# A change to a kernel

A Trainium2 kernel in Tile. Each change is traced through the code before it is run; then its result is given, and at the end why.

## The inputs

The reference program's inputs, by name, type and shape:

~~~text
x: float32 [8, 512, 512]
ctx_2048: float32 [8, 64, 512]
mask_BxS2_ik0: int32 [8, 64]
g_xattn: float32 [1]
g_ffn: float32 [1]
L0_xattn_Wq: float32 [512, 512]
L0_xattn_bq: float32 [512]
L0_xattn_Wk: float32 [512, 512]
L0_xattn_bk: float32 [512]
L0_xattn_Wv: float32 [512, 512]
L0_xattn_bv: float32 [512]
L0_xattn_Wo: float32 [512, 512]
L0_xattn_bo: float32 [512]
L0_xattn_ln_gamma: float32 [512]
L0_xattn_ln_beta: float32 [512]
L0_xattn_residual_scale: float32 []
L0_ffn_gate_w: float32 [2048, 512]
L0_ffn_gate_b: float32 [2048]
L0_ffn_val_w: float32 [2048, 512]
L0_ffn_val_b: float32 [2048]
L0_ffn_out_w: float32 [512, 2048]
L0_ffn_out_b: float32 [512]
~~~

## The kernel

This version passes the check below. Parts that the changes do not touch are left out, as marked.

~~~python
import math
from contextlib import ExitStack
import concourse.bass as bass
import concourse.tile as tile
from concourse import mybir
from concourse.masks import make_identity
from concourse._compat import with_exitstack
F32 = mybir.dt.float32
BF16 = mybir.dt.bfloat16
I32 = mybir.dt.int32
U8 = mybir.dt.uint8
AF = mybir.ActivationFunctionType
ALU = mybir.AluOpType
AX = mybir.AxisListType
P = 128
# ... lines 16 to 19 left out
MAGIC = 12582912.0
# ... lines 21 to 48 left out
):
    nc = tc.nc
    NT, D = x.shape
    T, B = mask.shape
    S = NT // B
    F = gate_w.shape[1]
    NH = 16
    HD = D // NH
    DC = D // P
    FC = F // P
    ST = S // P
    CT = B * T // P
    NW = 512
# ... lines 62 to 67 stand in the diff
    psum = ctx.enter_context(tc.tile_pool(name="psum", bufs=4, space=bass.MemoryType.PSUM))
    psum4 = ctx.enter_context(tc.tile_pool(name="psum4", bufs=4, space=bass.MemoryType.PSUM))
    dram = ctx.enter_context(tc.tile_pool(name="dram", bufs=2, space=bass.MemoryType.DRAM))
    def bank():
        return psum.tile([P, NW], F32, tag="bank", name="bank")
    def bcast(vec, dst):
        nc.sync.dma_start(out=dst, in_=vec.partition_broadcast(P))
    ident = const.tile([P, P], F32, name="ident")
    make_identity(nc, ident)
# ... lines 77 to 80 left out
    magic = const.tile([P, 1], F32, name="magic")
    nc.gpsimd.memset(magic, MAGIC)
    nmagic = const.tile([P, 1], F32, name="nmagic")
    nc.gpsimd.memset(nmagic, -MAGIC)
    kT = const.tile([P, DC, B * T], F32, name="kT")
# ... lines 86 to 88 left out
    cT_in = [work.tile([P, B * T], F32, tag="prob", name="cT_in", bufs=4) for _ in range(DC)]
# ... lines 90 to 97 left out
    xt = {}
    def load_x(b):
        for t in range(b * ST, (b + 1) * ST):
            xt[t] = xpool.tile([P, D], F32, tag="x", name="x", bufs=16)
            nc.sync.dma_start(out=xt[t], in_=x[t * P : (t + 1) * P, :])
    load_x(0)
    mask_i = const.tile([P, B], I32, name="mask_i")
# ... lines 105 to 117 left out
    bet_bc = const.tile([P, D], F32, name="bet_bc")
    bcast(ln_beta, bet_bc)
    bo_bc = const.tile([P, D], F32, name="bo_bc")
    ob_bc = const.tile([P, D], F32, name="ob_bc")
    esc = const.tile([P, B], F32, name="esc")
    esh = const.tile([P, B], F32, name="esh")
    attend_f = const.tile([P, B], F32, name="attend_f")
    most = const.tile([P, B], F32, name="most")
    def constants():
# ... lines 127 to 129 left out
        nc.vector.tensor_scalar(esh, attend_f, 50.0, -50.0, ALU.mult, ALU.add)
        nc.scalar.activation(tg, scal[:, 0:2], AF.Tanh)
        nc.vector.tensor_scalar(rs[:, 0:1], scal[:, 2:3], 0.0, RES_SCALE_MAX, ALU.max, ALU.min)
        nc.vector.tensor_tensor(rs[:, 1:2], rs[:, 0:1], rs[:, 0:1], ALU.mult)
        nc.vector.tensor_scalar(gam_bc, gam_bc, tg[:, 0:1], None, ALU.mult)
        nc.vector.tensor_scalar(bet_bc, bet_bc, tg[:, 0:1], None, ALU.mult)
    def sum_bounds():
        ps = bank()
        nc.tensor.matmul(ps[:, 0:B], ones, attend_f, start=True, stop=True)
        nc.vector.tensor_scalar(most, ps[:, 0:B], 0.5, 1e21, ALU.is_lt, ALU.mult)
        nc.vector.tensor_scalar(most, most, 1e9, None, ALU.add)
    tg = const.tile([P, 2], F32, name="tg")
    rs = const.tile([P, 2], F32, name="rs")
    mvall = const.tile([P, B * ST, 2], F32, name="mvall")
    ksum = const.tile([P, DC], F32, name="ksum")
    nok = const.tile([P, B], F32, name="nok")
    def rsqrt(dst, var, n=1):
        nc.vector.tensor_scalar(dst, var, EPS, None, ALU.add)
        nc.gpsimd.tensor_tensor(dst, dst, mhalf[:, :n], ALU.pow)
    st_ = {}
    def ln1_stats(b):
        mv = work.tile([P, ST, 2], F32, tag="ln1_mv", name="ln1_mv", bufs=2)
        for t in range(ST):
            st = work.tile([P, 6], F32, tag="ln1_st", name="ln1_st", bufs=2)
            nc.vector.bn_stats(st, xt[b * ST + t])
            nc.vector.bn_aggr(mv[:, t, :], st)
# ... lines 156 to 177 stand in the diff
        for c in range(DC):
            nc.tensor.matmul(
                ps, wq_sb[:, c, o * P : (o + 1) * P], hT[:, c, :],
                start=(c == 0), stop=(c == DC - 1),
            )
        qT = work.tile([P, S], F32, tag="qT", name="qT", bufs=DC)
        nc.scalar.activation(qT, ps, AF.Identity, bias=bq_sb[:, o : o + 1])
        st_[b, "qT", o] = qT
    def pair_up(b):
        src = vtok[(b % 2) * T : (b % 2 + 1) * T, b // 2, :].rearrange(
            "p (a e j r d) -> p e r a j d", e=2, j=2, r=2, d=HD
        )
        for q in range(2):
            dst = vx[b % 2][q * T : (q + 1) * T].rearrange("p (a e) j d -> p e a j d", e=2)
            for e in range(2):
                nc.gpsimd.tensor_copy(dst[:, e], src[:, e, q ^ e])
    def scores(b, a, pool, tag, prpool=work, prtag="prob"):
# ... lines 195 to 206 left out
        for ps in banks:
            pr = prpool.tile([P, S], F32, tag=prtag, name=prtag, bufs=4)
            nc.scalar.activation(
                pr, ps, AF.Exp, scale=esc[:, b : b + 1], bias=esh[:, b : b + 1]
# ... lines 211 to 213 left out
    def sums(b, a):
        banks = bank(), bank()
        for q, ps in enumerate(banks):
            for r, pr in enumerate(st_[b, "pr", a]):
                rows = slice(q * T, (q + 1) * T)
                nc.tensor.matmul(
                    ps[r * HD : (r + 1) * HD, :], ones[rows, :HD], pr[rows, :],
                    start=True, stop=True,
                )
        den = work.tile([P, 2, S], F32, tag="den", name="den", bufs=1)
        for q, ps in enumerate(banks):
            nc.scalar.copy(den[:, q, :], ps)
        rows = dram.tile([4, 2 * S], F32, tag="rows", name="rows")
        nc.sync.dma_start(out=rows, in_=den[0:P:HD].rearrange("r q n -> r (q n)"))
        dense = work.tile([P, S // 16], F32, tag="dense", name="dense", bufs=2)
        nc.sync.dma_start(out=dense, in_=rows.rearrange("r (c n) -> (r c) n", n=S // 16))
        st_[b, "dense", a] = dense
    def spread(b, a):
        if a == 0:
            st_[b, "rden"] = work.tile([P, 2, S // 16], F32, tag="rden", name="rden", bufs=2)
        rden = st_[b, "rden"][:, a, :]
        nc.vector.reciprocal(rden, st_[b, "dense", a])
        over = dram.tile([4, 2, S], F32, tag="over", name="over")
        nc.sync.dma_start(
            out=over.rearrange("r q s -> r (q s)").rearrange("r (c n) -> (r c) n", n=S // 16),
            in_=rden,
        )
        R = work.tile([P, 2, S], F32, tag="R", name="R", bufs=1)
        for r in range(4):
            nc.sync.dma_start(
                out=R[r * HD : (r + 1) * HD], in_=over[r].partition_broadcast(HD)
            )
        st_[b, "R", a] = R
    def values(b, a):
        prs, R = st_[b, "pr", a], st_[b, "R", a]
        banks = bank(), bank()
        for e in range(2):
            for r in range(4):
                q = r % 2 ^ e
                rows = slice(q * T, (q + 1) * T)
                nc.tensor.matmul(
                    banks[q][r * HD : (r + 1) * HD, :],
                    vx[b % 2][rows, 2 * a + e, r // 2, :], prs[r][rows, :],
                    start=True, stop=True,
                )
        for q, ps in enumerate(banks):
            cT = work.tile([P, S], F32, tag="cT", name="cT", bufs=DC)
            nc.vector.tensor_tensor(cT, ps, R[:, q, :], ALU.mult)
            st_[b, "cT", 2 * a + q] = cT
    def check_sums(b):
        r = st_[b, "rden"].rearrange("p a n -> p (a n)")
        ok = work.tile([P, 2 * S // 16], F32, tag="ok", name="ok", bufs=1)
        nc.vector.tensor_scalar(ok, r, most[:, b : b + 1], None, ALU.is_le)
        nc.vector.scalar_tensor_tensor(
            ok, r, 2e-22, ok, ALU.is_ge, ALU.mult, accum_out=nok[:, b : b + 1]
        )
    def project_out(b, t):
        mv = mvall[:, b * ST + t, :]
        ps = bank()
        for c in range(DC):
            nc.tensor.matmul(
                ps, st_[b, "cT", c][:, t * P : (t + 1) * P], wo_sb[:, c, :],
                start=(c == 0), stop=(c == DC - 1),
            )
        if t == 0:
            st_[b, "d"] = work.tile([P, ST, D], F32, tag="d", name="d")
        d = st_[b, "d"][:, t, :]
        nc.vector.tensor_tensor(d, ps, bo_bc, ALU.add)
        st = work.tile([P, 6], F32, tag="lnd_st", name="lnd_st", bufs=2)
        nc.vector.bn_stats(st, d)
        nc.vector.bn_aggr(mv, st)
        nc.vector.scalar_tensor_tensor(d, d, mv[:, 0:1], gam_bc, ALU.subtract, ALU.mult)
    def add_delta(b):
        a = work.tile([P, ST], F32, tag="lnd_a", name="lnd_a", bufs=2)
        nc.vector.tensor_scalar(
            a, mvall[:, b * ST : (b + 1) * ST, 1], rs[:, 1:2], None, ALU.mult
        )
        rsqrt(a, a, ST)
        nc.vector.tensor_scalar(a, a, rs[:, 0:1], None, ALU.mult)
        for t in range(ST):
            xs = xt[b * ST + t]
            nc.vector.scalar_tensor_tensor(
                xs, st_[b, "d"][:, t, :], a[:, t : t + 1], xs, ALU.mult, ALU.add
            )
    def verdict():
        chk = work.tile([P, 4], F32, tag="chk", name="chk")
        ok = work.tile([P, B], F32, tag="chk_n", name="chk_n")
        nc.vector.tensor_scalar(ok, nok, DC * 16 - 0.5, None, ALU.is_gt)
        nc.vector.tensor_reduce(chk[:, 0:1], ok, AX.X, ALU.min)
        for i, t in enumerate((mvall.rearrange("p t s -> p (t s)"), ksum)):
            fin = work.tile([P, t.shape[1]], F32, tag=f"fin{i}", name=f"fin{i}")
            nc.vector.tensor_scalar(fin, t, 0.0, 0.0, ALU.mult, ALU.is_equal)
            nc.vector.tensor_reduce(chk[:, i + 1 : i + 2], fin, AX.X, ALU.min)
        nc.vector.tensor_reduce(chk[:, 3:4], chk[:, 0:3], AX.X, ALU.add)
        nc.vector.tensor_scalar(chk[:, 3:4], chk[:, 3:4], 2.5, None, ALU.is_lt)
        ps = bank()
        nc.tensor.matmul(ps[:, 0:1], ones, chk[:, 3:4], start=True, stop=True)
        nc.vector.tensor_copy(bad, ps[:, 0:1])
    FP8 = mybir.dt.float8e4
    weights = {}
    gw = const.tile([P, 3], F32, name="gw")
    unit = const.tile([P, 3], F32, name="unit")
    for name, chunks in (("gate", DC), ("val", DC), ("out", FC)):
        weights[name] = const.tile([P, chunks, F * DC // chunks], FP8, name=f"{name}_tern")
    def ternary_load(name, w, chunks):
        per = chunks // DC
        part = []
        for q in range(DC):
            raw = stage.tile([P, F], F32, tag="wraw", name="wraw", bufs=DC)
# ... lines 323 to 326 left out
            part.append(raw)
        acc = stage.tile([P, DC], F32, tag="acc", name="acc", bufs=2)
        half = stage.tile([P, 3], F32, tag="half", name="half", bufs=2)
        st_[name] = part, half, acc
    def magnitude(name, q):
        part, _, acc = st_[name]
        junk = stage.tile([P, F], FP8, tag="junk", name="junk")
        nc.scalar.activation(
            junk, part[q], AF.Abs, accum_out=acc[:, q : q + 1], saturate=False
        )
    def mean(i, name):
        _, half, acc = st_[name]
        tot = stage.tile([P, 1], F32, tag="tot", name="tot", bufs=2)
        nc.vector.tensor_reduce(tot, acc, AX.X, ALU.add)
        ps = bank()
        nc.tensor.matmul(ps[:, 0:1], ones, tot, start=True, stop=True)
        g = gw[:, i : i + 1]
        nc.vector.tensor_scalar(g, ps[:, 0:1], 1.0 / (F * D), 1e-5, ALU.mult, ALU.max)
        nc.vector.tensor_scalar(half[:, 0:1], g, 0.5, None, ALU.mult)
        nc.vector.tensor_scalar(half[:, 1:2], g, -0.5, None, ALU.mult)
        nc.vector.reciprocal(half[:, 2:3], g)
    def ternary(name, q, rounded):
        part, half, _ = st_[name]
        flat = weights[name].rearrange("p c n -> p (c n)").rearrange("p (q m) -> p q m", q=DC)
        if rounded:
            w = part[q]
            nc.scalar.activation(w, w, AF.Identity, scale=half[:, 2:3], bias=magic)
            nc.scalar.activation(flat[:, q, :], w, AF.Sign, bias=nmagic, saturate=False)
            return
        neg = stage.tile([P, F], BF16, tag="wneg", name="wneg")
        nc.vector.tensor_scalar(neg, part[q], half[:, 1:2], None, ALU.is_lt)
        nc.vector.scalar_tensor_tensor(
            flat[:, q, :], part[q], half[:, 0:1], neg, ALU.is_gt, ALU.subtract, saturate=False
        )
    brow = const.tile([4 * ROWS, 2, NW], BF16, name="brow")
    def bias_load():
        bt = stage.tile([P, 2 * NW], F32, tag="bt", name="bt")
        nc.sync.dma_start(out=bt, in_=gv_rows)
        st_["bt"] = bt
    def bias_rows():
        bt = st_["bt"]
        rg = stage.tile([P, 1], F32, tag="rg", name="rg")
        m3 = stage.tile([P, 3], F32, tag="m3", name="m3")
        for r in range(4):
            rows = slice(r * ROWS, (r + 1) * ROWS)
            nc.vector.reciprocal(rg[rows, :], gw[rows, r % 2 : r % 2 + 1])
        for i in range(3):
            nc.vector.tensor_reduce(
                m3[:, i : i + 1],
                ident.rearrange("p (r k) -> p r k", k=ROWS)[:, :, i : i + 7 : 3],
                AX.XY, ALU.add,
# ... lines 378 to 380 left out
        for i in range(3):
            bp = stage.tile([P, 2 * NW], BF16, tag="wneg", name="bp")
            nc.vector.tensor_copy(bp, bt)
            if i < 2:
                nc.vector.tensor_tensor(bt, bt, bp, ALU.subtract)
            if i == 0:
                nc.vector.tensor_scalar(flat, bp, m3[:, 0:1], None, ALU.mult)
            else:
                nc.vector.scalar_tensor_tensor(
                    flat, bp, m3[:, i : i + 1], flat, ALU.mult, ALU.add
                )
    u = const.tile([P, ST, P], BF16, name="u")
    nc.gpsimd.memset(u, 0.0)
# ... lines 394 to 425 stand in the diff
        ub = fp.tile([P, ST, 3], BF16, tag="ub", name="ub", bufs=2)
        ur = fp.tile([P, ST], F32, tag="ur", name="ur", bufs=2)
        nc.vector.tensor_copy(ub[:, :, 0], s)
        nc.vector.tensor_tensor(ur, s, ub[:, :, 0], ALU.subtract)
        nc.vector.tensor_copy(ub[:, :, 1], ur)
        nc.vector.tensor_tensor(ub[:, :, 2], ur, ub[:, :, 1], ALU.subtract)
        for r in range(4):
            nc.gpsimd.tensor_copy(
                u[:, :, r * ROWS : r * ROWS + 9].rearrange("p g (j i) -> p g j i", i=3),
                ub.unsqueeze(3).to_broadcast([P, ST, 3, 3]),
# ... lines 436 to 445 stand in the diff
        nc.sync.dma_start_transpose(out=xqT, in_=xq)
        st_[b, "xqT", i] = xqT
        st_[b, "h", i] = None
    def ffn_mid(b, i, jj):
        xqT, sgv, uT = st_[b, "xqT", i], *st_[b, "in"][1:]
        if jj == 0:
            st_[b, "h", i] = fp.tile([P, F], F32, tag="h", name="h", bufs=2)
        h = st_[b, "h", i]
        four = [psum4.tile([P, NW], F32, tag="four", name="four") for _ in range(4)]
        for r, ps in enumerate(four):
            rows = slice(r * ROWS, (r + 1) * ROWS)
            nc.tensor.matmul(ps, uT[rows, i, :], brow[rows, jj, :], start=True, stop=False)
        for r, ps in enumerate(four):
            cols = slice((2 * jj + r // 2) * NW, (2 * jj + r // 2 + 1) * NW)
            w = weights["val" if r % 2 else "gate"]
# ... lines 461 to 464 left out
        for k in range(2):
            cols = slice((2 * jj + k) * NW, (2 * jj + k + 1) * NW)
            gate = fp.tile([P, NW], F32, tag="gate", name="gate", bufs=3)
            nc.scalar.activation(gate, four[2 * k], AF.Silu, scale=sgv[:, 0, i : i + 1])
            nc.vector.scalar_tensor_tensor(
                h[:, cols], four[2 * k + 1], sgv[:, 1, i : i + 1], gate, ALU.mult, ALU.mult
            )
    def ffn_quant(b, i):
        h = st_[b, "h", i]
        gx = fp.tile([P, 1], F32, tag="h_g", name="h_g", bufs=4)
        nc.vector.tensor_reduce(gx, h, AX.X, ALU.max, apply_absolute_value=True)
        nc.vector.tensor_scalar(gx, gx, 1e-5, 1.0 / QMAX, ALU.max, ALU.mult)
        s = fp.tile([P, 1], F32, tag="h_s", name="h_s", bufs=4)
# ... lines 478 to 483 stand in the diff
            nc.scalar.activation(h[:, cols], h[:, cols], AF.Identity, scale=s, bias=magic)
            nc.vector.tensor_scalar(hq, h[:, cols], MAGIC, None, ALU.subtract)
# ... lines 486 to 492 stand in the diff
        for c in range(FC):
            hqT = st_[b, "hqT", i, c // (FC // 2)]
            nc.tensor.matmul(
                ps, hqT[:, c % (FC // 2), :], weights["out"][:, c, :],
                start=(c == 0), stop=(c == FC - 1),
            )
        o = fp.tile([P, D], F32, tag="o", name="o", bufs=2)
        nc.vector.scalar_tensor_tensor(o, ps, st_[b, "so", i], xt[t], ALU.mult, ALU.add)
        nc.sync.dma_start(out=out[t * P : (t + 1) * P, :], in_=o)
    staging, fp = ExitStack(), None
    stage = staging.enter_context(tc.tile_pool(name="stage", bufs=1, side="right"))
    ternary_load("gate", gate_w, DC)
# ... lines 505 to 507 left out
    bcast(out_b, ob_bc)
    ln1_stats(0)
    kbanks = [bank() for _ in range(DC)]
    for c in range(DC):
        for o in range(DC):
            nc.tensor.matmul(
                kbanks[o], wk_sb[c][:, o * P : (o + 1) * P], cT_in[c],
                start=(c == 0), stop=(c == DC - 1),
            )
    for o in range(DC):
        nc.scalar.activation(
            kT[:, o, :], kbanks[o], AF.Identity, bias=bk_sb[:, o : o + 1],
# ... lines 520 to 527 stand in the diff
            nc.tensor.matmul(
                ps, cT_in[c][:, t * P : (t + 1) * P], wv_sb[:, c, :],
                start=(c == 0), stop=(c == DC - 1),
            )
        nc.vector.tensor_tensor(vtok[:, t, :], ps, bv_bc, ALU.add)
        magnitude("gate", t)
    for r in range(4):
        src = wo.rearrange("(c g p) n -> g p c n", g=4, p=HD)[r]
        dst = wo_sb[r * HD : (r + 1) * HD]
        if r % 2 == 0:
            nc.sync.dma_start(out=dst, in_=src)
            continue
        for q in range(2):
# ... lines 541 to 710 stand in the diff
    tc: tile.TileContext,
    x: bass.AP,
    cx: bass.AP,
    mask: bass.AP,
    g_xattn: bass.AP,
    g_ffn: bass.AP,
# ... lines 717 to 734 left out
):
    nc = tc.nc
    NT, D = x.shape
    T, B = mask.shape
    S = NT // B
    F = gate_b.shape[0]
    NH = 16
    HD = D // NH
    DC = D // P
    FC = F // P
    ST = S // P
    NTILE = NT // P
    CT = B * T // P
    NW = 512
# ... lines 749 to 751 left out
    const = ctx.enter_context(tc.tile_pool(name="const", bufs=1))
# ... lines 753 to 755 left out
    def bank(dtype=F32):
        return psum.tile([P, NW if dtype == F32 else 2 * NW], dtype, tag="bank", name="bank")
    def bcast(vec, dst):
        nc.sync.dma_start(out=dst, in_=vec.partition_broadcast(P))
    ident = const.tile([P, P], F32, name="ident")
    make_identity(nc, ident)
    ident16 = const.tile([P, P], BF16, name="ident16")
    nc.vector.tensor_copy(ident16, ident)
# ... lines 764 to 768 left out
    xt = [
        x_lo.tile([P, D], F32, tag=f"x{i}", name=f"x{i}") for i in range(N_LO * ST)
    ]
    def load_x(b):
        for t in range(b * ST, (b + 1) * ST):
            nc.sync.dma_start(out=xt[t], in_=x[t * P : (t + 1) * P, :])
    def rsqrt(dst, var, n=1):
        nc.vector.tensor_scalar(dst, var, EPS, None, ALU.add)
        nc.gpsimd.tensor_tensor(dst, dst, mhalf[:, :n], ALU.pow)
    def nan_to_num(dst, src, pool):
        neg = pool.tile([P, D], F32, tag="clean_neg", name="clean_neg")
        fin = pool.tile([P, D], U8, tag="clean_fin", name="clean_fin")
        nc.vector.tensor_scalar(dst, src, FLT_MAX, LIM, ALU.is_gt, ALU.mult)
        nc.vector.tensor_scalar(neg, src, -FLT_MAX, -LIM, ALU.is_lt, ALU.mult)
        nc.vector.tensor_tensor(dst, dst, neg, ALU.add)
        nc.vector.tensor_scalar(fin, src, 0.0, 0.0, ALU.mult, ALU.is_equal)
        nc.vector.copy_predicated(dst, fin, src)
    attn = ExitStack()
    apool = attn.enter_context(tc.tile_pool(name="apool", bufs=1))
    work = attn.enter_context(tc.tile_pool(name="work", bufs=1))
    kT = apool.tile([P, DC, B * T], F32, name="kT")
# ... lines 790 to 809 left out
    mask_i = apool.tile([P, B], I32, name="mask_i")
# ... lines 811 to 823 left out
    bet_bc = apool.tile([P, D], F32, name="bet_bc")
    bcast(ln_beta, bet_bc)
    wo_sb = apool.tile([P, DC, D], F32, name="wo_sb")
    nc.sync.dma_start(out=wo_sb, in_=wo.rearrange("(c p) o -> p c o", p=P))
    hi = apool.tile([P, B], F32, name="hi")
    nc.vector.tensor_copy(hi, mask_i)
    nc.vector.tensor_scalar(hi, hi, 0.5, 2.0 * bound, ALU.is_gt, ALU.mult)
    nc.vector.tensor_scalar(hi, hi, -bound, None, ALU.add)
    tg = const.tile([P, 2], F32, name="tg")
    nc.scalar.activation(tg, scal[:, 0:2], AF.Tanh)
# ... lines 834 to 836 left out
    nc.vector.tensor_scalar(gam_bc, gam_bc, tg[:, 0:1], None, ALU.mult)
    nc.vector.tensor_scalar(bet_bc, bet_bc, tg[:, 0:1], None, ALU.mult)
    def layernorm_stats(src, tag):
        st = work.tile([P, 6], F32, tag=f"{tag}_st", name=f"{tag}_st", bufs=2)
        nc.vector.bn_stats(st, src)
        mv = work.tile([P, 2], F32, tag=f"{tag}_mv", name=f"{tag}_mv", bufs=6)
        nc.vector.bn_aggr(mv, st)
        return mv
    def ln1(b):
        hT = work.tile([P, DC, S], F32, tag="T8", name="hT")
        for t in range(ST):
            src = xt[b * ST + t]
            mv = layernorm_stats(src, "ln1")
            rstd = work.tile([P, 1], F32, tag="ln1_r", name="ln1_r", bufs=4)
            rsqrt(rstd, mv[:, 1:2])
            hs = work.tile([P, D], F32, tag="hs", name="hs", bufs=2)
            nc.vector.tensor_scalar(hs, src, mv[:, 0:1], rstd, ALU.subtract, ALU.mult)
            nc.gpsimd.tensor_tensor(src, src, bet_bc, ALU.add)
            ps = bank()
            for c in range(DC):
                nc.tensor.transpose(ps[:, c * P : (c + 1) * P], hs[:, c * P : (c + 1) * P], ident)
            nc.scalar.copy(
                hT[:, :, t * P : (t + 1) * P], ps.rearrange("p (c t) -> p c t", c=DC)
            )
        return hT
    def queries(hT):
        qT = work.tile([P, DC, S], F32, tag="qT", name="qT")
        for o in range(DC):
            ps = bank()
            for c in range(DC):
                nc.tensor.matmul(
                    ps, wq_sb[:, c, o * P : (o + 1) * P], hT[:, c, :],
                    start=(c == 0), stop=(c == DC - 1),
                )
            raw = work.tile([P, S], F32, tag="raw", name="q_raw", bufs=2)
            nc.scalar.activation(raw, ps, AF.Identity, bias=bq_sb[:, o : o + 1])
            nan_to_num(qT[:, o, :], raw, work)
        return qT
    def pair_up(b):
        for h in range(P // HD):
            rows = slice(h * HD, (h + 1) * HD)
            nc.gpsimd.tensor_copy(
                kp[rows, :, (h % 2) * T : (h % 2 + 1) * T], kT[rows, :, b * T : (b + 1) * T]
            )
        src = vtok[(b % 2) * T : (b % 2 + 1) * T, b // 2, :].rearrange(
            "p (n h d) -> p n h d", h=2, d=HD
        )
        for hh in range(2):
            nc.scalar.copy(vp[hh * T : (hh + 1) * T, :, hh, 0:HD], src[:, :, hh, :])
    def attend(b, qT):
        ctok = work.tile([P, ST, D], F32, tag="ctok", name="ctok")
        for o in range(DC):
            pr = work.tile([P, 2, S], F32, tag="prob", name="prob", bufs=2)
            for j in range(2):
                rows = slice(j * 2 * HD, (j + 1) * 2 * HD)
                ps = bank()
# ... lines 893 to 895 left out
                nc.scalar.activation(pr[:, j, :], sc, AF.Exp, scale=rsqrt_hd)
            for half in range(2):
                ps = bank()
                pc = ps[:, : 4 * 2 * (HD + 1)].rearrange("p (t n d) -> p t n d", t=2, d=HD + 1)
                for i in range(2):
                    t = half * 2 + i
# ... lines 902 to 910 left out
                nc.vector.tensor_tensor(
                    ctok[:, half * 2 : half * 2 + 2, o * P : (o + 1) * P].rearrange(
# ... lines 913 to 919 left out
    def ctx_T(ctok):
        cT = work.tile([P, DC, S], F32, tag="T8", name="cT")
        for t in range(ST):
            ps = bank()
            for c in range(DC):
                nc.tensor.transpose(
                    ps[:, c * P : (c + 1) * P], ctok[:, t, c * P : (c + 1) * P], ident
                )
            nc.scalar.copy(
# ... lines 929 to 931 left out
    def project_out(b, cT):
        for t in range(ST):
            ps = bank()
# ... lines 935 to 940 left out
            nc.vector.tensor_tensor(raw, ps, bo_bc, ALU.add)
            d = work.tile([P, D], F32, tag="d", name="d", bufs=2)
            nan_to_num(d, raw, work)
            mv = layernorm_stats(d, "lnd")
            a = work.tile([P, 1], F32, tag="lnd_a", name="lnd_a", bufs=4)
            nc.vector.tensor_scalar(a, mv[:, 1:2], rs[:, 1:2], None, ALU.mult)
            rsqrt(a, a)
            nc.vector.tensor_scalar(a, a, rs[:, 0:1], None, ALU.mult)
            nc.vector.scalar_tensor_tensor(d, d, mv[:, 0:1], gam_bc, ALU.subtract, ALU.mult)
            xs = xt[b * ST + t]
            nc.vector.scalar_tensor_tensor(xs, d, a, xs, ALU.mult, ALU.add)
    weights = {}
    gw = const.tile([P, 3], F32, name="gw")
    def ternary(i, name, w, chunks):
# ... lines 955 to 958 left out
        part = []
        acc = stage.tile([P, DC], F32, tag="acc", name="acc", bufs=2)
        for q in range(DC):
            raw = stage.tile([P, F], F32, tag="wraw", name="wraw", bufs=DC)
# ... lines 963 to 967 left out
            part.append(raw)
        tot = stage.tile([P, 1], F32, tag="tot", name="tot", bufs=2)
        nc.vector.tensor_reduce(tot, acc, AX.X, ALU.add)
        ps = bank()
        nc.tensor.matmul(ps[:, 0:1], ones, tot, start=True, stop=True)
        g = gw[:, i : i + 1]
        nc.vector.tensor_scalar(g, ps[:, 0:1], 1.0 / (F * D), 1e-5, ALU.mult, ALU.max)
        half = stage.tile([P, 2], F32, tag="half", name="half", bufs=2)
        nc.vector.tensor_scalar(half[:, 0:1], g, 0.5, None, ALU.mult)
        nc.vector.tensor_scalar(half[:, 1:2], g, -0.5, None, ALU.mult)
        for q in range(DC):
            neg = stage.tile([P, F], BF16, tag="wneg", name="wneg", bufs=1)
            nc.vector.tensor_scalar(neg, part[q], half[:, 1:2], None, ALU.is_lt)
            nc.vector.scalar_tensor_tensor(
                flat[:, q, :], part[q], half[:, 0:1], neg, ALU.is_gt, ALU.subtract
# ... lines 983 to 986 left out
    cT = work.tile([P, DC, B * T], F32, tag="T8", name="cxT")
    for c in range(CT):
        ps = bank()
        for i in range(DC):
            nc.tensor.transpose(ps[:, i * P : (i + 1) * P], cat[:, c, i * P : (i + 1) * P], ident)
        nc.scalar.copy(cT[:, :, c * P : (c + 1) * P], ps.rearrange("p (i t) -> p i t", i=DC))
    for o in range(DC):
        ps = bank()
# ... lines 995 to 1000 left out
        nc.scalar.activation(raw, ps, AF.Identity, bias=bk_sb[:, o : o + 1])
        nan_to_num(kT[:, o, :], raw, work)
    for t in range(CT):
        ps = bank()
# ... lines 1005 to 1010 left out
        nc.vector.tensor_tensor(raw, ps, bv_bc, ALU.add)
# ... lines 1012 to 1014 left out
    stage = staging.enter_context(tc.tile_pool(name="stage", bufs=1, side="right"))
    for b in range(B):
        if b == N_LO - 1:
            staging.close()
            x_hi = ctx.enter_context(tc.tile_pool(name="x_hi", bufs=1, side="right"))
            for i in range(N_LO * ST, NTILE):
                xt.append(x_hi.tile([P, D], F32, tag=f"x{i}", name=f"x{i}"))
        if b + 1 < B:
            load_x(b + 1)
        if b == 0:
            hT = ln1(0)
        pair_up(b)
        qT = queries(hT)
        if b == 0:
            ternary(0, "gate", gate_w, DC)
        ctok = attend(b, qT)
        if b == 0:
            ternary(1, "val", val_w, DC)
        cT = ctx_T(ctok)
        project_out(b, cT)
        if b == 1:
            ternary(2, "out", out_w, FC)
        if b + 1 < B:
            hT = ln1(b + 1)
    attn.close()
    fp = ctx.enter_context(tc.tile_pool(name="fp", bufs=1))
# ... lines 1041 to 1044 left out
    ob_bc = fp.tile([P, D], F32, name="ob_bc")
    bcast(out_b, ob_bc)
    nc.vector.tensor_scalar(ob_bc, ob_bc, tg[:, 1:2], None, ALU.mult)
    unit = fp.tile([P, 3], F32, name="unit")
    nc.vector.tensor_scalar(unit, gw, 1.0 / QMAX, None, ALU.mult)
    nc.vector.tensor_scalar(unit[:, 2:3], unit[:, 2:3], tg[:, 1:2], None, ALU.mult)
    wg, wv_t, wo_t = weights["gate"], weights["val"], weights["out"]
    def scale_of(src, tag):
        gx = fp.tile([P, 1], F32, tag=f"{tag}_g", name=f"{tag}_g", bufs=4)
        nc.vector.tensor_reduce(gx, src, AX.X, ALU.max, apply_absolute_value=True)
# ... lines 1055 to 1059 left out
    def ffn_in(t):
        xs = xt[t]
        st = fp.tile([P, 6], F32, tag="ln2_st", name="ln2_st", bufs=2)
        nc.vector.bn_stats(st, xs)
        mv = fp.tile([P, 2], F32, tag="ln2_mv", name="ln2_mv", bufs=2)
        nc.vector.bn_aggr(mv, st)
        rstd = fp.tile([P, 1], F32, tag="ln2_r", name="ln2_r", bufs=2)
        rsqrt(rstd, mv[:, 1:2])
        h2 = fp.tile([P, D], F32, tag="h2", name="h2", bufs=2)
        nc.vector.tensor_scalar(h2, xs, mv[:, 0:1], rstd, ALU.subtract, ALU.mult)
        nc.gpsimd.tensor_tensor(xs, xs, ob_bc, ALU.add)
        gx, s = scale_of(h2, "x")
        sgv = fp.tile([P, 2], F32, tag="sgv", name="sgv", bufs=4)
# ... lines 1073 to 1076 left out
        ps = bank(BF16)
# ... lines 1078 to 1082 left out
    def ffn_mid(xqT, sgv):
        h = fp.tile([P, F], F32, tag="h", name="h", bufs=3)
        for j in range(F // NW):
# ... lines 1086 to 1096 left out
            val = fp.tile([P, NW], F32, tag="val", name="val", bufs=4)
# ... lines 1098 to 1101 left out
        gx, s = scale_of(h, "h")
        so = fp.tile([P, 1], F32, tag="so", name="so", bufs=4)
# ... lines 1104 to 1108 left out
    def ffn_out(t, hq, so):
# ... lines 1110 to 1121 left out
        ps = bank()
# ... lines 1123 to 1128 left out
    last = None
    for t in range(NTILE):
        mid = ffn_mid(*ready)
# ... lines 1132 to 1135 left out
        last = (t, *mid)
# ... lines 1137 to 1141 left out
):
    nc = tc.nc
    with tc.tile_pool(name="flag", bufs=1) as flag:
# ... lines 1145 to 1154 left out
):
# ... lines 1156 to 1159 left out
    B, S, D = x.shape
# ... lines 1161 to 1210 left out
~~~

## The check

Each version is built for the chip and then run in the instruction-level simulator with its race detector on. The run must end, and the outputs must be finite and agree with the reference within bounds. A version can fail by a data race, a semaphore race, a deadlock, NaN or inf, wrong values, a read of memory that it has not written, or a refusal by the build. The simulator fills memory that was never written with NaN and refuses most reads of bytes that still belong to an earlier tile. Tile gives a tile its slot at its first write; tiles of one tag take their slots in the order in which the code first writes them, while other ready work may be reordered; a deadlock over slots is found when the kernel is built. The race detector takes semaphore waits and drains, with what follows from them, as order. Queue order serves between TensorE's matmuls and transposes, except in the row-tile case below; on another engine it does not order a compute instruction's write after an earlier compute instruction's read, whatever the distance. It also counts as data races, when nothing orders them, two engines on one PSUM bank and 32-partition quadrant, reads included; two matmuls from different row tiles of one tiling mode into one bank and quadrant; and two Pool instructions in which different Q7 cores both read or both write the same 16 partitions, the cores being counted from each operand's start partition. A wait on an engine's compute instruction covers its earlier compute instructions. Most reads of SBUF or PSUM bytes last written under another tensor's name are refused, padding included.

## Change 1, to the kernel above

~~~diff
--- before.py
+++ after.py
@@ -62,6 +62,19 @@
     ROWS = 32
     rsqrt_hd = 1.0 / max(math.sqrt(HD), 1e-8)
     assert D == NW and HD == 32 and T == 64 and DC == 4 and ST == 4 and F == 4 * NW
+    def in_order(first):
+        last = {}
+        for ins in list(nc.cur_bb.bb.instructions)[first:]:
+            if ins.engine in last:
+                tc.add_manual_dep(
+                    ins, last[ins.engine],
+                    mybir.DependencyInfo(
+                        mybir.DependencyClass.NoSync, mybir.DependencyReason.DATA
+                    ),
+                    reason="in order",
+                )
+            last[ins.engine] = ins.name
+    first = len(nc.cur_bb.bb.instructions)
     const = ctx.enter_context(tc.tile_pool(name="const", bufs=1))
     xpool = ctx.enter_context(tc.tile_pool(name="xpool", bufs=1))
     work = ctx.enter_context(tc.tile_pool(name="work", bufs=1))
@@ -156,22 +169,27 @@
         rstd = work.tile([P, ST], F32, tag="ln1_r", name="ln1_r", bufs=2)
         rsqrt(rstd, mv[:, :, 1], ST)
         st_[b, "ln1"] = mv, rstd
-    def ln1(b, t):
+    def ln1(b, *ts):
         mv, rstd = st_[b, "ln1"]
-        if t == 0:
+        for t in ts:
+            src = xt[b * ST + t]
+            hs = work.tile([P, D], F32, tag="hs", name="hs", bufs=2)
+            nc.vector.tensor_scalar(
+                hs, src, mv[:, t, 0:1], rstd[:, t : t + 1], ALU.subtract, ALU.mult
+            )
+            nc.gpsimd.tensor_tensor(src, src, bet_bc, ALU.add)
+            st_[b, "hs", t] = hs
+    def ln1_turn(b, *ts):
+        if 0 in ts:
             st_[b, "hT"] = work.tile([P, DC, S], F32, tag="hT", name="hT")
-        src = xt[b * ST + t]
-        hs = work.tile([P, D], F32, tag="hs", name="hs", bufs=2)
-        nc.vector.tensor_scalar(
-            hs, src, mv[:, t, 0:1], rstd[:, t : t + 1], ALU.subtract, ALU.mult
-        )
-        nc.gpsimd.tensor_tensor(src, src, bet_bc, ALU.add)
-        ps = bank()
-        for c in range(DC):
-            nc.tensor.transpose(ps[:, c * P : (c + 1) * P], hs[:, c * P : (c + 1) * P], ident)
-        nc.scalar.copy(
-            st_[b, "hT"][:, :, t * P : (t + 1) * P], ps.rearrange("p (c t) -> p c t", c=DC)
-        )
+        for t in ts:
+            hs = st_[b, "hs", t]
+            ps = bank()
+            for c in range(DC):
+                nc.tensor.transpose(ps[:, c * P : (c + 1) * P], hs[:, c * P : (c + 1) * P], ident)
+            nc.scalar.copy(
+                st_[b, "hT"][:, :, t * P : (t + 1) * P], ps.rearrange("p (c t) -> p c t", c=DC)
+            )
     def queries(b, o):
         hT = st_[b, "hT"]
         ps = bank()
@@ -394,32 +412,39 @@
     def ffn_stats(b, step):
         if step == 0:
             mv = fp.tile([P, ST, 2], F32, tag="ln2_mv", name="ln2_mv", bufs=2)
-            for i in range(ST):
+            rstd = fp.tile([P, ST], F32, tag="ln2_r", name="ln2_r", bufs=2)
+            nm = fp.tile([P, ST], F32, tag="ln2_n", name="ln2_n", bufs=2)
+            gx = fp.tile([P, ST], F32, tag="x_g", name="x_g", bufs=2)
+            st_[b, "ln2"] = mv, rstd, nm, gx
+        mv, rstd, nm, gx = st_[b, "ln2"]
+        if step < 2:
+            for i in range(2 * step, 2 * step + 2):
                 st = fp.tile([P, 6], F32, tag="ln2_st", name="ln2_st", bufs=2)
                 nc.vector.bn_stats(st, xt[b * ST + i])
                 nc.vector.bn_aggr(mv[:, i, :], st)
-            rstd = fp.tile([P, ST], F32, tag="ln2_r", name="ln2_r", bufs=2)
-            rsqrt(rstd, mv[:, :, 1], ST)
-            gx = fp.tile([P, ST], F32, tag="x_g", name="x_g", bufs=2)
-            st_[b, "ln2"] = mv, rstd, gx
+            if step:
+                nc.vector.tensor_scalar(nm, mv[:, :, 0], -1.0, None, ALU.mult)
+                rsqrt(rstd, mv[:, :, 1], ST)
             return
-        mv, rstd, gx = st_[b, "ln2"]
-        if step < 3:
-            for i in range(2 * step - 2, 2 * step):
+        if step == 2:
+            for i in range(ST):
                 xs = xt[b * ST + i]
                 h2 = fp.tile([P, D], F32, tag="h2", name="h2", bufs=ST)
-                nc.vector.tensor_scalar(
-                    h2, xs, mv[:, i, 0:1], rstd[:, i : i + 1], ALU.subtract, ALU.mult
-                )
+                nc.scalar.activation(h2, xs, AF.Identity, bias=nm[:, i : i + 1])
                 nc.gpsimd.tensor_tensor(xs, xs, ob_bc, ALU.add)
-                nc.vector.tensor_reduce(
-                    gx[:, i : i + 1], h2, AX.X, ALU.max, apply_absolute_value=True
-                )
                 st_[b, "h2", i] = h2
             return
+        if step < 5:
+            for i in range(2 * step - 6, 2 * step - 4):
+                nc.vector.tensor_reduce(
+                    gx[:, i : i + 1], st_[b, "h2", i], AX.X, ALU.max, apply_absolute_value=True
+                )
+            return
+        nc.vector.tensor_tensor(gx, gx, rstd, ALU.mult)
         nc.vector.tensor_scalar(gx, gx, 1e-5, 1.0 / QMAX, ALU.max, ALU.mult)
         s = fp.tile([P, ST], F32, tag="x_s", name="x_s", bufs=2)
         nc.vector.reciprocal(s, gx)
+        nc.vector.tensor_tensor(rstd, rstd, s, ALU.mult)
         sgv = fp.tile([P, 2, ST], F32, tag="sgv", name="sgv", bufs=2)
         for i in range(2):
             nc.vector.tensor_scalar(sgv[:, i, :], gx, unit[:, i : i + 1], None, ALU.mult)
@@ -436,10 +461,10 @@
             )
         uT = fp.tile([P, ST, P], BF16, tag="uT", name="uT", bufs=2)
         nc.sync.dma_start_transpose(out=uT, in_=u.rearrange("p g k -> p (g k)"))
-        st_[b, "in"] = s, sgv, uT
+        st_[b, "in"] = rstd, sgv, uT
     def ffn_in(b, i):
         h2, s = st_[b, "h2", i], st_[b, "in"][0]
-        nc.vector.tensor_scalar(h2, h2, s[:, i : i + 1], MAGIC, ALU.mult, ALU.add)
+        nc.scalar.activation(h2, h2, AF.Identity, scale=s[:, i : i + 1], bias=magic)
         xq = fp.tile([P, D], BF16, tag="xq", name="xq", bufs=2)
         nc.vector.tensor_scalar(xq, h2, MAGIC, None, ALU.subtract)
         xqT = fp.tile([P, DC, P], BF16, tag="xqT", name="xqT", bufs=2)
@@ -478,6 +503,10 @@
         nc.vector.reciprocal(s, gx)
         so = fp.tile([P, 1], F32, tag="so", name="so", bufs=4)
         nc.gpsimd.tensor_tensor(so, gx, unit[:, 2:3], ALU.mult)
+        st_[b, "so", i] = so
+        st_[b, "h_s", i] = s
+    def ffn_quant2(b, i):
+        h, s = st_[b, "h", i], st_[b, "h_s", i]
         for half in range(2):
             cols = slice(half * F // 2, (half + 1) * F // 2)
             hq = fp.tile([P, F // 2], BF16, tag="hq", name="hq", bufs=2)
@@ -486,7 +515,6 @@
             hqT = fp.tile([P, FC // 2, P], BF16, tag="hqT", name="hqT", bufs=2)
             nc.sync.dma_start_transpose(out=hqT, in_=hq)
             st_[b, "hqT", i, half] = hqT
-        st_[b, "so", i] = so
     def ffn_out(b, i):
         t = b * ST + i
         ps = bank()
@@ -520,8 +548,9 @@
             accum_out=ksum[:, o : o + 1],
         )
     constants()
-    for t in range(ST):
-        ln1(0, t)
+    for t in range(0, ST, 2):
+        ln1(0, t, t + 1)
+        ln1_turn(0, t, t + 1)
     for t in range(CT):
         ps = bank()
         for c in range(DC):
@@ -541,170 +570,236 @@
             nc.sync.dma_start(out=dst[:, q::2, :], in_=src[:, 1 - q :: 2, :])
     pair_up(0)
     queries(0, 0)
+    queries(0, 1)
     mean(0, "gate")
-    for o in range(DC):
-        ternary("gate", o, o % 2 == 1)
-        if o:
-            queries(0, o)
+    ternary("gate", 0, False)
+    queries(0, 2)
+    ternary("gate", 1, True)
+    ternary("gate", 2, False)
+    queries(0, 3)
     ternary_load("val", val_w, DC)
     tiles = [(f, i) for f in range(B) for i in range(ST)]
-    done = {"in": 0, "mid": 0, "out": 0}
+    done = {"in": 0, "mid": 0, "max": 0, "quant": 0, "out": 0}
+    def take(name, part):
+        if done[name] < len(tiles):
+            part(*tiles[done[name]])
+            done[name] += 1
     def tile_in():
-        if done["in"] < len(tiles):
-            ffn_in(*tiles[done["in"]])
-            done["in"] += 1
+        take("in", ffn_in)
     def tile_mid(half):
-        n = tiles[done["mid"]]
-        ffn_mid(*n, half)
-        if half:
-            ffn_quant(*n)
-            done["mid"] += 1
+        ffn_mid(*tiles[done["mid"]], half)
+        done["mid"] += half
+    def tile_max():
+        take("max", ffn_quant)
+    def tile_quant():
+        take("quant", ffn_quant2)
     def tile_out():
-        if done["out"] < done["mid"]:
-            ffn_out(*tiles[done["out"]])
-            done["out"] += 1
-    def next_ln1(b):
-        if b + 1 < B:
-            for t in range(ST):
-                ln1(b + 1, t)
-    def next_query(b, o):
-        if b + 1 < B:
-            queries(b + 1, o)
+        if done["out"] < done["quant"]:
+            take("out", ffn_out)
+    def ln1_of(b, *ts):
+        if b < B:
+            ln1(b, *ts)
+    def turn_of(b, *ts):
+        if b < B:
+            ln1_turn(b, *ts)
+    def query(b, o):
+        if b < B:
+            queries(b, o)
     def attend_first():
         ln1_stats(1)
+        ln1(1, 0, 1)
         scores(0, 0, psum4, "four")
+        ternary("gate", 3, True)
+        ln1_turn(1, 0, 1)
+        ln1(1, 2, 3)
+        sums(0, 0)
+        ln1_turn(1, 2, 3)
+        scores(0, 1, psum4, "four", stage, "prob2")
+        query(1, 0)
         magnitude("val", 0)
         magnitude("val", 1)
-        next_ln1(0)
-        sums(0, 0)
-        scores(0, 1, psum4, "four", stage, "prob2")
-        next_query(0, 0)
-        magnitude("val", 2)
-        magnitude("val", 3)
         spread(0, 0)
         sums(0, 1)
-        next_query(0, 1)
+        query(1, 1)
+        magnitude("val", 2)
+        query(1, 2)
+        magnitude("val", 3)
+        spread(0, 1)
+        values(0, 0)
+        query(1, 3)
         mean(1, "val")
         ternary("val", 0, False)
         ternary("val", 1, True)
-        spread(0, 1)
-        next_query(0, 2)
+        values(0, 1)
         ternary("val", 2, False)
         ternary("val", 3, True)
         ternary_load("out", out_w, FC)
         load_x(2)
-        values(0, 0)
-        next_query(0, 3)
-        values(0, 1)
-        bias_rows()
+        pair_up(1)
         for t in range(ST):
             project_out(0, t)
             magnitude("out", t)
         sum_bounds()
         check_sums(0)
         ln1_stats(2)
+        ln1(2, 0, 1)
         add_delta(0)
-    def last_weights():
-        mean(2, "out")
-        for t in range(ST):
-            ternary("out", t, t % 2 == 1)
-        nc.vector.tensor_scalar(ob_bc, ob_bc, tg[:, 1:2], None, ALU.mult)
-        nc.vector.tensor_copy(unit, gw)
-        nc.vector.tensor_scalar(unit[:, 2:3], unit[:, 2:3], tg[:, 1:2], None, ALU.mult)
+    def last_weights(step):
+        if step == 0:
+            mean(2, "out")
+            bias_rows()
+        if step == 1:
+            ternary("out", 0, False)
+            ternary("out", 1, True)
+        if step == 2:
+            ternary("out", 2, False)
+            ternary("out", 3, True)
+            nc.vector.tensor_scalar(ob_bc, ob_bc, tg[:, 1:2], None, ALU.mult)
+            nc.vector.tensor_copy(unit, gw)
+            nc.vector.tensor_scalar(unit[:, 2:3], unit[:, 2:3], tg[:, 1:2], None, ALU.mult)
     def attend_second(b):
         nonlocal fp
         scores(b, 0, psum4, "four")
-        next_ln1(b)
+        ln1_turn(b + 1, 0, 1)
+        ln1(b + 1, 2, 3)
         sums(b, 0)
-        next_query(b, 0)
-        last_weights()
+        ln1_turn(b + 1, 2, 3)
+        query(b + 1, 0)
+        last_weights(0)
+        scores(b, 1, psum4, "four", stage, "prob2")
+        query(b + 1, 1)
+        spread(b, 0)
+        sums(b, 1)
+        last_weights(1)
+        query(b + 1, 2)
+        values(b, 0)
+        spread(b, 1)
+        query(b + 1, 3)
+        last_weights(2)
+        values(b, 1)
         staging.close()
         fp = ctx.enter_context(tc.tile_pool(name="fp", bufs=1, side="right"))
         load_x(b + 2)
-        ffn_stats(b - 1, 0)
-        spread(b, 0)
-        next_query(b, 1)
-        values(b, 0)
-        ffn_stats(b - 1, 1)
-        scores(b, 1, psum4, "four")
-        ffn_stats(b - 1, 2)
-        next_query(b, 2)
-        sums(b, 1)
-        ffn_stats(b - 1, 3)
-        next_query(b, 3)
-        spread(b, 1)
-        tile_in()
-        tile_in()
-        ln1_stats(b + 2)
-        tile_mid(0)
-        values(b, 1)
+        for step in range(6):
+            ffn_stats(b - 1, step)
+        pair_up(b + 1)
         project_out(b, 0)
-        tile_mid(1)
         tile_in()
         project_out(b, 1)
+        tile_in()
         tile_mid(0)
         project_out(b, 2)
         tile_mid(1)
-        tile_out()
+        tile_max()
         project_out(b, 3)
+        tile_mid(0)
+        tile_quant()
+        check_sums(b)
+        ln1_stats(b + 2)
+        ln1_of(b + 2, 0, 1)
     def attend(b):
         scores(b, 0, psum, "bank")
-        tile_mid(0)
-        sums(b, 0)
+        add_delta(b - 1)
+        if b == 2:
+            turn_of(b + 1, 0, 1)
+            tile_mid(1)
+            tile_out()
+            tile_max()
+            ln1_of(b + 1, 2, 3)
+            sums(b, 0)
+            tile_in()
+            tile_mid(0)
+            tile_quant()
+        else:
+            tile_mid(0)
+            turn_of(b + 1, 0, 1)
+            sums(b, 0)
+            ln1_of(b + 1, 2, 3)
+        tile_in()
         tile_out()
         ffn_stats(b - 1, 0)
+        tile_mid(1)
+        ffn_stats(b - 1, 1)
+        turn_of(b + 1, 2, 3)
+        tile_max()
+        query(b + 1, 0)
         spread(b, 0)
-        tile_mid(1)
-        next_ln1(b)
-        tile_in()
-        next_query(b, 0)
+        ffn_stats(b - 1, 2)
+        tile_quant()
         tile_mid(0)
-        ffn_stats(b - 1, 1)
-        next_query(b, 1)
+        ffn_stats(b - 1, 3)
+        query(b + 1, 1)
+        ffn_stats(b - 1, 4)
+        ffn_stats(b - 1, 5)
         values(b, 0)
         tile_mid(1)
-        ffn_stats(b - 1, 2)
+        tile_in()
         scores(b, 1, psum, "bank")
+        tile_max()
         tile_out()
-        ffn_stats(b - 1, 3)
+        tile_quant()
+        tile_mid(0)
+        sums(b, 1)
+        query(b + 1, 2)
         tile_in()
+        tile_mid(1)
+        tile_max()
+        tile_out()
         if b + 2 < B:
             load_x(b + 2)
+        spread(b, 1)
+        tile_quant()
+        values(b, 1)
         tile_mid(0)
-        sums(b, 1)
-        next_query(b, 2)
-        spread(b, 1)
+        query(b + 1, 3)
+        tile_in()
         tile_mid(1)
-        tile_in()
-        next_query(b, 3)
+        if b + 1 < B:
+            pair_up(b + 1)
+        project_out(b, 0)
+        tile_max()
         tile_out()
+        tile_quant()
+        project_out(b, 1)
         if b + 2 < B:
             ln1_stats(b + 2)
-        values(b, 1)
+        project_out(b, 2)
+        check_sums(b)
+        project_out(b, 3)
+        ln1_of(b + 2, 0, 1)
+    attend_first()
+    attend_second(1)
+    for b in range(2, B):
+        attend(b)
+    tile_mid(0)
+    add_delta(B - 1)
+    tile_in()
+    tile_out()
+    ffn_stats(B - 1, 0)
+    ffn_stats(B - 1, 1)
+    tile_mid(1)
+    ffn_stats(B - 1, 2)
+    tile_max()
+    verdict()
+    tile_mid(0)
+    ffn_stats(B - 1, 3)
+    tile_quant()
+    ffn_stats(B - 1, 4)
+    ffn_stats(B - 1, 5)
+    tile_in()
+    tile_out()
+    tile_mid(1)
+    tile_max()
+    while done["mid"] < len(tiles):
         tile_mid(0)
-        project_out(b, 0)
-        tile_mid(1)
-        tile_in()
-        project_out(b, 1)
-        project_out(b, 2)
-        tile_out()
-        project_out(b, 3)
-    attend_first()
-    for b in range(1, B):
-        pair_up(b)
-        (attend if b > 1 else attend_second)(b)
-        check_sums(b)
-        add_delta(b)
-    verdict()
-    for n in range(len(tiles) - done["mid"]):
-        tile_mid(0)
-        for step in ((0, 1), (2, 3), (), (), (), ())[n]:
-            ffn_stats(B - 1, step)
+        tile_quant()
         tile_in()
         tile_out()
         tile_mid(1)
-    while done["out"] < len(tiles):
-        tile_out()
+        tile_max()
+    tile_quant()
+    tile_out()
+    in_order(first)
 @with_exitstack
 def general_path(
     ctx: ExitStack,
~~~

### Trace

1. Hunks in order.
 - `in_order(first)` chains each engine's instructions by NoSync edges in code order.
 - `ln1` splits into `ln1` (DVE, Pool; tag `hs`, 2 slots) and `ln1_turn` (banks, `hT`).
 - `ffn_stats` has six steps and a new tag `ln2_n`; `h2` comes from ScalarE unscaled, and `rstd` is folded in later.
 - `ffn_in` scales on ScalarE.
 - `ffn_quant` splits; `st_[b,"h_s",i]` is new.
 - The prologue pairs ln1 tiles; `ternary("gate", 3, True)` moves into `attend_first`.
 - `attend_first`, `attend_second`, `attend` and the tail are reordered; `add_delta`, `check_sums` and `pair_up` move.

2. The main question comes from the chain: can an instruction wait for a slot whose last reader sits later on the same engine, or behind it through another? Each tag needs a walk. V is computed with `magnitude("gate", t)` over CT tiles, and four parts exist, so CT=4 and B=8, giving 32 FFN tiles.

3. `hs`, 2 slots. The order is ln1(0,0,1), turn, ln1(0,2,3), turn; then ln1(1,0,1), turn, ln1(1,2,3), turn; ln1(2,0,1) ends `attend_first`, and its turn comes in `attend_second(1)` before ln1(2,2,3). `attend(2)` repeats this with 3. No third `hs` is written before a turn frees one. `hT`, one slot: turn(b+1,0,1) always follows query(b,3).

4. `wraw`, 4 slots. `ternary_load("val")` now precedes `ternary("gate", 3, True)`. Does val's fourth raw block forever? Its DMA wants the slot of gate part 3, freed by two ScalarE activations after scores(0,0). ScalarE before them has only Exp, fed by kT, qT and constants. If the load is on SP, SP merely stalls; the stall feeds nothing in scores(0,0). The issuing line is among 323 to 326, left out; only a ScalarE issue would close a cycle, and the printed loads all use `nc.sync`. load_x(1) is also in left-out lines; the diff does not add or remove it.

5. `R`, one slot. `attend_first` runs spread(0,0), then spread(0,1), then values(0,0). R(0,1)'s DMA stalls SP until the DVE multiply of values(0,0). That multiply reads R(0,0), already issued, plus matmuls of `vx` and `prob`. No SP instruction stands between spread(0,1) and values(0,0), so SP resumes. In `attend_second` and `attend`, values(b,0) comes before spread(b,1).

6. `prob` and `prob2`, 4 slots each. scores(1,0) follows values(0,0); scores(1,1) uses `prob2` after values(0,1). Its readers sums(1,1) and values(1,1) precede `staging.close()`. `attend` runs values(b,0) before scores(b,1). `qT`: query(b+1,0) follows scores(b,0), which by the head grouping needs chunks 0 and 1; the lines that index it are left out, and the old order gave query 0 and 1 the same standing before scores 1. `cT`: project_out(b,3) precedes values(b+1,0).

7. `d`, one slot: add_delta(b-1) opens attend(b), before project_out(b,0). `rden`, 2 slots: check_sums(b) ends each round. `vx[b % 2]`: pair_up(b+1) follows values(b-1,1).

8. FFN counters. attend_second ends with in=2, mid=1 plus half 0 of tile 1, max=1, quant=1, out=0. attend(2): mid=2, out=1, max=2, in=3, half 0 of tile 2, quant=2, in=4, out=2, mid=3, max=3, quant=3, half 0 of 3, mid=4, in=5, max=4, out=3, quant=4, half 0 of 4, in=6, mid=5, max=5, out=4. Then load_x(4) needs the slots of x tiles 0 to 3: exactly four outs have been issued, so SP stalls only on earlier work. Afterwards quant=5, half 0 of 5, in=7, mid=6, max=6, out=5, quant=6.

9. attend(3), the other branch: half 0 of 6, in=8, out=6, mid=7, max=7, quant=7, half 0 of 7, mid=8, in=9, max=8, out=7, quant=8, half 0 of 8, in=10, mid=9, max=9, out=8, then load_x(5), needing eight outs. The end is in=11, mid=10, quant=10, out=9, i.e. +4 each. After b=7: 27, 26, 26, 25.

10. Slots by those sequences. `hqT`, 2 slots for two halves: quant(n+1) follows out(n); the runs alternate out, quant everywhere. `xqT`, 2: in(3) follows mid1(1), in(6) follows mid1(4), in(7) follows mid1(5). `h`, 2: half 0 of 2 follows quant of 0. `h2`, 4: ffn_stats(1,2) comes at in=4, ffn_stats(2,2) at in=8, ffn_stats(7,2) at in=28.

11. Tail: half 0 of 26, in=28, out=26, mid=27, max=27, half 0 of 27, quant=27, stats 3 to 5, in=29, out=27, mid=28, max=28. Four loop trips: quant 28 to 31, in up to 32, out 28 to 31, mid 32, max 32. The last quant and out reach 32. No output tile is missed, and tile 28 enters after step 5.

12. Are the values kept? `nm` is minus the mean, so `h2` = x − mean; gx = max|h2|·rstd, clamped as before; `rstd*s` becomes `st_[b,"in"][0]`. ScalarE computes scale·h2 + MAGIC in a single rounded multiply-add (the Trainium skill, "ScalarE: Activation LUTs"), so rounding to integers still works. Steps 3 and 4 reduce indices 0,1 and 2,3. The Pool add to `xs` follows the ScalarE read by a tracked dependency. Operands are [P,1] SBUF columns, legal for ScalarE.

13. Is anything read before it is written? `bias_rows` needs gw columns 0 and 1: mean(1) is done, and it runs before the stage closes. `unit` and `ob_bc` are finished in last_weights(2), before ffn_stats(0,0). `most` is set before check_sums(0). The verdict follows all check_sums and mvall writes. `hs` and `h_s` keys exist before use.

14. Could the NoSync edges drop a wait? The Trainium skill notes that a same-engine read after write on VectorE needs a semaphore. The call only records an added edge from the later instruction to the earlier; nothing printed removes the traced dependency. Whether a pair with both kinds keeps the stronger is not shown, so some doubt stays.

15. Space: one `[P, ST]` tag is added in `fp`; growth is tiny.

16. Weighing: no certain fault was found. The riskiest new access is the load of val's fourth `wraw` ahead of gate quarter 3, closed by `ternary("gate", 3, True)` standing after only scores(0,0) on ScalarE; next is load_x(4), closed by the fourth `tile_out()` just before it. The residual risks are a deadlock from an unseen issuing engine and a race from merged edges. The forecast is a pass.

Verdict before the run: it passes the check (chance of passing: 79 in 100).

### Result

The version passed the check.

## Why change 1 passed

A near version read memory that it had not written, or went out of bounds:

~~~text
RuntimeError: Attempt to read data for sbuf tensor nok_148 (id: 47) accessed memory that's partially uninitialized
~~~

From that version to this one:

~~~diff
--- before.py
+++ after.py
@@ -695,4 +695,5 @@
         tile_mid(0)
         tile_quant()
+        check_sums(b)
         ln1_stats(b + 2)
         ln1_of(b + 2, 0, 1)
~~~

`verdict()` reads every column of `nok` in `nc.vector.tensor_scalar(ok, nok, DC * 16 - 0.5, None, ALU.is_gt)`. The only printed writer is `check_sums(b)`, which fills one column through `accum_out=nok[:, b : b + 1]`. Before the change the loop over `range(1, B)` called it for each batch after the first. The change removes that loop, so each new routine must carry its own call.

`attend_first` calls `check_sums(0)`, `attend(b)` calls it for batches 2 to 7, and `attend_second(1)` must cover batch 1. The added `check_sums(b)`, after `tile_quant()` there, does so. Its inputs exist by then: `sum_bounds()` filled `most` in `attend_first`, and both `spread` calls of batch 1 have written their parts of `rden`.

The near version lacks just that line. Column 1 of `nok` then has no writer, and the message names sbuf tensor `nok_148` as "partially uninitialized", which fits one missing column of eight. The message names the tensor but not the reader; the only printed read of `nok` is the one in `verdict()`. The deciding rule, that a read of unwritten bytes is refused, comes from the check and the message. The column count comes from the code.

On a chip. No chip run of this version is shown, and a pass in the simulator leaves that open.

The trace in hindsight. The deciding place is step 13, "The verdict follows all check_sums and mvall writes". It is true, but it does not list the calls by batch, so column 1, the fragile one, is never shown to be covered by `attend_second(1)`. Step 3 is slightly false: "ln1(2,0,1) ends `attend_first`"; `add_delta(0)` is the last call, which leaves the slot walk intact. Step 7 is loose in the same way: `scores(b, 0, psum, "bank")` stands before `add_delta(b - 1)` in `attend`, and `check_sums(b)` does not end a round, since `project_out(b, 3)` and `ln1_of(b + 2, 0, 1)` follow it there; the orders that the `d` and `rden` slots need still hold. Step 11 puts quant=27 before stats 3, while the code calls `ffn_stats(B - 1, 3)` first; the counters do not change. Recounting steps 8 to 11 gives the same counters, 27, 26, 26, 25 after batch 7 and 32 at the end. Steps 4 and 6 rested partly on left-out lines (the issuer of the `wraw` loads, the chunks read by `scores`), and step 14 on unseen merging of edges. The pass settles those doubts for build and simulator only.

To carry over. When a reordering breaks up a loop whose call writes one column per batch, list the new call for every batch against the later read of the whole tensor, and check that each call's inputs are already written.
